# A change to a kernel

A Trainium2 kernel in raw Bass. Each change is traced through the code before it is run; then its result is given, and at the end why.

## The inputs

From the reference program:

~~~python
kernel_name = 'mk_flamingo_gated_d1_seqx_r4_7b8cae'
~~~

The reference program's inputs, by name, type and shape:

~~~text
x: float32 [4, 512, 512]
ctx_1024: float32 [4, 512, 256]
g_xattn: float32 [1]
g_ffn: float32 [1]
L0_xattn_Wq: float32 [128, 256]
L0_xattn_bq: float32 [128]
L0_xattn_Wk: float32 [128, 256]
L0_xattn_bk: float32 [128]
L0_ffn_weight: float32 [512, 512]
L0_ffn_gamma: float32 [512]
L0_ffn_beta: float32 [512]
L0_ffn_ln_weight: float32 [512]
L0_ffn_ln_bias: float32 [512]
~~~

## The kernel

This version passes the check below. Parts that the changes do not touch are left out, as marked.

~~~python
import concourse.bass as bass
from concourse import mybir
from contextlib import ExitStack
def flamingo_block_kernel(nc, x, x_t, ctx_t, g_xattn, g_ffn, wq_t, bq, wk_t, bk,
                          weight_t, gamma, beta, ln_weight, ln_bias_t, out):
    f32 = mybir.dt.float32
    f32r = mybir.dt.float32r
    ALU = mybir.AluOpType
    ACT = mybir.ActivationFunctionType
    AX = mybir.AxisListType
    P = 128
    B, L, N = x.shape
    C = ctx_t.shape[1]
    D = wq_t.shape[1]
    T = L // P
    KN = N // P
    KC = C // P
    EPS = 1e-5
    WARM = 7
    HALF = T // 2
    es = ExitStack()
    with es:
        def sb(name, shape, dt=f32):
            return es.enter_context(nc.sbuf_tensor(name, shape, dt))
        def pb(name, shape):
            return es.enter_context(nc.psum_tensor(name, shape, f32))
        def sem(name):
            return es.enter_context(nc.semaphore(name))
# ... lines 29 to 42 left out
        lnb_col = sb("lnb_col", [P, KN])
        lnb = sb("lnb", [P, KN, P], f32r)
        gates = sb("gates", [P, 2])
        tanh_g = sb("tanh_g", [P, 2])
        w_maxes = sb("w_maxes", [P, KN])
        w_max = sb("w_max", [P, 1])
        w_scale = sb("w_scale", [P, 1])
# ... lines 50 to 55 left out
        x_sb = sb("x_sb", [P, T, N])
# ... lines 57 to 70 left out
        mv1 = sb("mv1", [P, T, 2])
        unread = sb("unread", [P, 2, N])
        neg_mean1 = sb("neg_mean1", [P, T])
        sq_sum1 = sb("sq_sum1", [P, T])
        var1 = sb("var1", [P, T])
        rstd1 = sb("rstd1", [P, T])
        y_scale = sb("y_scale", [P, T])
        y_bias = sb("y_bias", [P, T])
        st2 = sb("st2", [P, T, 6])
        mv2 = sb("mv2", [P, T, 2])
        var2 = sb("var2", [P, T])
        rstd2 = sb("rstd2", [P, T])
        x1 = sb("x1", [P, T, N])
        zw = sb("zw", [P, T, N])
# ... lines 85 to 89 left out
        ps_y = [pb(f"ps_y{i}", [P, L]) for i in range(2)]
# ... lines 91 to 95 left out
        gates_in = sem("gates_in")
# ... lines 97 to 100 left out
        x_in = [sem(f"x_in{t}") for t in range(T)]
        xt_in = [sem(f"xt_in{t}") for t in range(T)]
        out_stored = [sem(f"out_stored{t}") for t in range(T)]
        ident_done = sem("ident_done")
        tanh_done = sem("tanh_done")
# ... lines 106 to 110 left out
        lnb_done = sem("lnb_done")
# ... lines 112 to 136 left out
        mean1_done = sem("mean1_done")
        square1_done = sem("square1_done")
        var1_done = sem("var1_done")
        scale1_done = sem("scale1_done")
        x_biased = sem("x_biased")
        later_zeroed = sem("later_zeroed")
        rstd1_done = sem("rstd1_done")
        ln1_done = sem("ln1_done")
        x1_done = sem("x1_done")
        stat1 = sem("stat1")
        stat2 = sem("stat2")
        rstd2_done = sem("rstd2_done")
        zw_done = sem("zw_done")
        x1b_done = sem("x1b_done")
        out_done = sem("out_done")
        last_out_done = sem("last_out_done")
        last_stored = sem("last_stored")
        STAT2 = 2 * T + 2
        block = es.enter_context(nc.Block())
        score_first = (ps_score[0], ps_score[1], ps_turn[0], ps_turn[1])
        prob_first = (ps_score[0], ps_score[1], ps_ffn[0], ps_y[1])
# ... lines 158 to 160 left out
        half_bank = (ps_ffn[T % 2], ps_score[0])
        def is_first(b):
            return b == 0
        def prob_bank(b, t):
            return (prob_first if is_first(b) else prob_later)[t]
        def score_bank(b, t):
            return score_first[t] if is_first(b) else ps_score[t % 2]
        @block.sync
        def _(sp):
            def load_ctx(b):
                for k in range(KC):
                    sp.dma_start(ctx_sb[:, b, k, :], ctx_t[b, k * P:(k + 1) * P, :]).then_inc(ctx_in[b][k], 16)
            def load_xt(b, t):
                sp.dma_start(xt_raw[:, t, :, :], x_t[b, t, :, :, :]).then_inc(xt_in[t], 16)
            def load_x(b, t):
                sp.dma_start(x_sb[:, t, :], x[b, t * P:(t + 1) * P, :]).then_inc(x_in[t], 16)
            def store(b, t):
                sp.wait_ge(out_done, T * b + t + 1)
                sp.dma_start(out[b, t * P:(t + 1) * P, :], x1[:, t, :]).then_inc(out_stored[t], 16)
            for t in range(T):
                sp.sem_inc(out_stored[t], 16)
            sp.dma_start(wq_sb[:, :, :], wq_t.rearrange("(k p) d -> p k d", p=P)).then_inc(wq_in, 16)
            load_ctx(0)
            sp.dma_start(wk_sb[:, :, :], wk_t.rearrange("(k p) d -> p k d", p=P)).then_inc(wk_in, 16)
            load_ctx(1)
            for b in range(2, B):
                load_ctx(b)
            for t in range(T):
                load_x(0, t)
            for t in range(T):
                load_xt(0, t)
            for k in range(KN):
# ... lines 193 to 196 left out
            def load_next(b, t):
                sp.wait_ge(x1_done, T * b + t + 1)
                load_x(b + 1, t)
                sp.wait_ge(xt_lo_done, T * b + t + 1)
                load_xt(b + 1, t)
# ... lines 202 to 231 left out
        def _(pe):
            def project(b, j):
                if proj_bank[b] is ps_turn:
                    pe.wait_ge(exp_done, T)
                bank = proj_bank[b][j]
                if b == 0 or (b, j) == (1, 0):
                    for k in range(KC):
                        if j == 0:
                            pe.wait_ge(ctx_in[b][k], 16)
                        mm = pe.matmul(bank[:, :], (wq_sb, wk_sb)[j][:, k, :], ctx_sb[:, b, k, :],
                                       start=(k == 0), stop=(k == KC - 1))
                    mm.then_inc(proj_ready, 1)
                    return
                w_hi, w_lo = ((wq_hi, wq_lo), (wk_hi, wk_lo))[j]
                i = b - 1
                pe.wait_ge(w_lo_done, 2)
                pe.wait_ge(ctx_hi_done[i], 1)
                for n, (lhs, rhs) in enumerate(((w_hi, ctx_hi), (w_lo, ctx_hi), (w_hi, ctx_lo))):
                    if n == 2:
                        pe.wait_ge(ctx_lo_done, i + 1)
                    for k in range(KC):
                        mm = pe.matmul(bank[:, :], lhs[:, k, :], rhs[:, i, k, :],
                                       start=(n == 0 and k == 0), stop=(n == 2 and k == KC - 1))
                mm.then_inc(proj_ready, 1)
            def scores(b, t):
                if t == 0:
                    pe.wait_ge(proj_lo, 2 * (b + 1))
                if not is_first(b) and t >= 2:
                    pe.wait_ge(exp_done, T * b + t - 1)
                for i, (lhs, rhs) in enumerate(((q_hi, k_hi), (q_hi, k_lo), (q_lo, k_hi))):
                    mm = pe.matmul(score_bank(b, t)[:, :], lhs[:, b, t * P:(t + 1) * P], rhs[:, b, :],
                                   start=(i == 0), stop=(i == 2))
                mm.then_inc(score_ready, 1)
            def turn(bank, src, ready):
                for k in range(KN):
                    mm = pe.transpose(bank[:, k * P:(k + 1) * P], src[:, k * P:(k + 1) * P], ident[:, :])
                mm.then_inc(ready, 1)
            def turn_prob(b, t):
                pe.wait_ge(prob_done, T * b + t + 1)
                if is_first(b):
                    if t >= 2:
                        pe.wait_ge(proj_lo, (5, 4)[t - 2])
                elif t < 2:
                    pe.wait_ge(exp_done, T * b + t + 3)
                else:
                    pe.wait_ge(x1_done, T * (b - 1) + t + 1)
                turn(prob_bank(b, t), prob[:, t, :], pt_ready)
            def turn_ffn(b, t):
                pe.wait_ge(zw_done, T * b + t + 1)
                turn(ps_turn[t % 2], zw[:, t, :], zt_ready)
            def attend(b, t):
# ... lines 283 to 285 left out
                        pe.wait_ge(pt_lo_done, T * b + 3)
                pe.wait_ge(xt_hi_done, T * b + t + 1)
                if t >= 2:
                    pe.wait_ge(x1_done, T * b + t - 1)
                for i, (lhs, rhs) in enumerate(((xt_hi, pt_hi), (xt_lo, pt_hi), (xt_hi, pt_lo))):
                    if i == 1:
                        pe.wait_ge(xt_lo_done, T * b + t + 1)
# ... lines 293 to 298 left out
            def feed(b, t):
                pe.wait_ge(zt_hi_done, T * b + t + 1)
                pe.wait_ge(ffn_evac, T * b + max(t, 1))
                if is_first(b) and t == 1:
                    pe.wait_ge(scale_done, 1)
                for i, lhs in enumerate((zt_hi, zt_lo)):
                    if i == 1:
                        pe.wait_ge(zt_lo_done, T * b + t + 1)
                    for k in range(KN):
                        mm = pe.matmul(ps_ffn[(t + 1) % 2][:, :], lhs[:, t % 2, k, :], w_sign[:, k, :],
                                       start=(k == 0 and i == 0), stop=(k == KN - 1 and i == 1))
                mm.then_inc(ffn_ready, 1)
            def spread_max():
                pe.wait_ge(wmax_done, KN + 1)
                pe.wait_ge(ffn_evac, 1)
                pe.transpose(ps_ffn[0][:, :P], w_max[:, 0:1].broadcast_to([P, P]), ident[:, :])\
                  .then_inc(max_spread, 1)
            def back(b):
                scores(b + 1, 0)
                attend(b, 1)
                scores(b + 1, 1)
                turn_ffn(b, 0)
                attend(b, 2)
                turn_ffn(b, 1)
                scores(b + 1, 2)
                scores(b + 1, 3)
                if is_first(b):
                    spread_max()
                feed(b, 0)
                attend(b, 3)
                turn_ffn(b, 2)
                turn_prob(b + 1, 0)
                turn_prob(b + 1, 1)
                turn_prob(b + 1, 2)
                feed(b, 1)
                turn_prob(b + 1, 3)
                feed(b, 2)
                turn_ffn(b, 3)
                attend(b + 1, 0)
                feed(b, 3)
# ... lines 339 to 363 left out
            project(0, 0)
            pe.wait_ge(wk_in, 16)
            project(0, 1)
            for t in range(T):
                scores(0, t)
            project(1, 0)
            project(1, 1)
            project(2, 0)
            project(2, 1)
# ... lines 373 to 380 left out
            pe.wait_ge(sign_done, 1)
            pe.wait_ge(lnb_done, 2)
            for k in range(KN):
                mm = pe.matmul(ps_ffn[0][:, :], lnb[:, k, :], w_sign[:, k, :],
# ... lines 385 to 390 left out
        def _(act):
            act.wait_ge(half_done, 1)
            nc.scalar.activation(table_in[:, :], neg_half[:, :], ACT.Tanh).then_inc(table_done, 1)
            act.wait_ge(table_done, 1)
            act.dma_start(bqk[:, 0:1], bq.rearrange("(p a) -> p a", a=1)).then_inc(bias_in, 16)
            act.dma_start(bqk[:, 1:2], bk.rearrange("(p a) -> p a", a=1)).then_inc(bias_in, 16)
            act.dma_start(gates[:, 0:1], g_xattn.rearrange("(a n) -> a n", a=1).broadcast_to([P, 1]))\
               .then_inc(gates_in, 16)
            act.dma_start(gates[:, 1:2], g_ffn.rearrange("(a n) -> a n", a=1).broadcast_to([P, 1]))\
               .then_inc(gates_in, 16)
            act.dma_start(lnb_col[:, :], ln_bias_t[:, :]).then_inc(gates_in, 16)
            def round_qk(b, j):
                dst = (q_hi, k_hi)[j][:, b, :]
                act.wait_ge(proj_ready, 2 * b + j + 1)
                nc.scalar.activation(dst, proj_bank[b][j][:, :], ACT.Identity,
                                     bias=bqk[:, j:j + 1]).then_inc(proj_hi, 1)
            def round_ctx(b):
                for k in range(KC):
                    act.wait_ge(ctx_in[b][k], 16)
                nc.scalar.activation(ctx_hi[:, b - 1, :, :], ctx_sb[:, b, :, :], ACT.Copy)\
                         .then_inc(ctx_hi_done[b - 1], 1)
            def exps(b, t):
                act.wait_ge(max_done, T * b + t + 1)
                nc.scalar.activation(prob[:, t, :], score_bank(b, t)[:, :], ACT.Exp,
                                     bias=neg_max[:, t:t + 1], accum_out=row_sum[:, t:t + 1])\
                         .then_inc(exp_done, 1)
            def normalise(b, t):
                act.wait_ge(inv_done, T * b + t + 1)
                nc.scalar.activation(prob[:, t, :], prob[:, t, :], ACT.Copy,
                                     scale=row_inv[:, t:t + 1]).then_inc(prob_done, 1)
            def split_xt(b, t):
                act.wait_ge(xt_in[t], 16 * (b + 1))
                act.wait_ge(y_ready, T * (b - 1) + t + 1)
                nc.scalar.activation(xt_hi[:, t, :, :], xt_raw[:, t, :, :], ACT.Copy)\
                         .then_inc(xt_hi_done, 1)
            def stats_x(b, t):
                act.wait_ge(x_in[t], 16 * (b + 1))
                nc.scalar.activation(unread[:, 0, :], x_sb[:, t, :], ACT.Copy, scale=-1.0 / N,
                                     accum_out=neg_mean1[:, t:t + 1]).then_inc(mean1_done, 1)
                act.wait_ge(mean1_done, HALF * (b - 1) + t + 1)
                if t > 0:
                    act.wait_ge(square1_done, HALF * (b - 1) + t)
                nc.scalar.activation(unread[:, 1, :], x_sb[:, t, :], ACT.Square, bias=neg_mean1[:, t:t + 1],
                                     accum_out=sq_sum1[:, t:t + 1]).then_inc(square1_done, 1)
            def bias_x(b):
                act.wait_ge(ln1_done, 2 * b + 1)
                for t in range(T):
                    nc.scalar.activation(x_sb[:, t, :], x_sb[:, t, :], ACT.Identity,
                                         bias=y_bias[:, t:t + 1]).then_inc(x_biased, 1)
            def turned_prob_hi(b, t):
                act.wait_ge(pt_ready, T * b + t + 1)
                nc.scalar.activation(pt_hi[:, :, t * P:(t + 1) * P],
                                     prob_bank(b, t)[:, :].rearrange("p (k m) -> p k m", k=KN), ACT.Copy)\
                         .then_inc(pt_hi_done, 1)
            def turned_ffn_hi(b, t):
                act.wait_ge(zt_ready, T * b + t + 1)
                nc.scalar.activation(zt_hi[:, t % 2, :, :],
                                     ps_turn[t % 2][:, :].rearrange("p (k m) -> p k m", k=KN), ACT.Copy)\
                         .then_inc(zt_hi_done, 1)
            def back(b):
                exps(b + 1, 0)
                stats_x(b + 1, 0)
                exps(b + 1, 1)
                normalise(b + 1, 0)
                turned_ffn_hi(b, 0)
                normalise(b + 1, 1)
                turned_ffn_hi(b, 1)
                exps(b + 1, 2)
                exps(b + 1, 3)
                normalise(b + 1, 2)
                normalise(b + 1, 3)
                split_xt(b + 1, 0)
                turned_ffn_hi(b, 2)
                turned_prob_hi(b + 1, 0)
                turned_prob_hi(b + 1, 1)
                turned_prob_hi(b + 1, 2)
                stats_x(b + 1, 1)
                turned_prob_hi(b + 1, 3)
                split_xt(b + 1, 1)
                split_xt(b + 1, 2)
                turned_ffn_hi(b, 3)
                split_xt(b + 1, 3)
                bias_x(b + 1)
            for arrived, w, hi in ((wq_in, wq_sb, wq_hi), (wk_in, wk_sb, wk_hi)):
                act.wait_ge(arrived, 16)
                nc.scalar.activation(hi[:, :, :], w[:, :, :], ACT.Copy).then_inc(w_hi_done, 1)
            act.wait_ge(bias_in, 16 * 2)
            round_qk(0, 0)
            round_qk(0, 1)
            exps(0, 0)
            round_ctx(2)
            exps(0, 1)
            exps(0, 2)
            round_qk(1, 0)
            exps(0, 3)
            act.wait_ge(gates_in, 16 * 3)
            nc.scalar.activation(tanh_g[:, :], gates[:, :], ACT.Tanh).then_inc(tanh_done, 1)
            nc.scalar.activation(lnb[:, :, :P // 2], lnb_col[:, :].unsqueeze(2).broadcast_to([P, KN, P // 2]),
                                 ACT.Copy).then_inc(lnb_done, 1)
            round_qk(1, 1)
            normalise(0, 0)
            normalise(0, 1)
# ... lines 493 to 499 left out
            for k in range(KN):
                act.wait_ge(w_in[k], 16)
            nc.scalar.activation(w_sign[:, :, :], w_raw[:, :, :], ACT.Sign).then_inc(sign_done, 1)
            round_qk(3, 1)
            bias_x(0)
            act.wait_ge(xt_hi_done, HALF)
            for t in range(HALF, T):
                act.wait_ge(xt_in[t], 16)
                nc.scalar.activation(xt_hi[:, t, :, :], xt_raw[:, t, :, :], ACT.Copy).then_inc(xt_hi_done, 1)
            act.wait_ge(rows_in, 48)
            nc.scalar.activation(shift[:, :], shift[:, :], ACT.Copy, scale=tanh_g[:, 1:2])\
                     .then_inc(shift_done, 1)
            act.wait_ge(ffn_ready, 1)
            nc.scalar.activation(shift_h[:, :], ps_ffn[0][:, :], ACT.Copy).then_inc(ffn_evac, 1)
            for b in range(B - 1):
                back(b)
            for t in range(T):
                turned_ffn_hi(B - 1, t)
        @block.vector
        def _(dve):
            def row_max(b, t):
                dve.wait_ge(score_ready, T * b + t + 1)
                nc.vector.tensor_reduce(neg_max[:, t:t + 1], score_bank(b, t)[:, :], AX.X, ALU.max,
                                        negate=True).then_inc(max_done, 1)
            def invert(b, t):
                dve.wait_ge(exp_done, T * b + t + 1)
                nc.vector.reciprocal(row_inv[:, t:t + 1], row_sum[:, t:t + 1]).then_inc(inv_done, 1)
            def rest_qk(b, j):
                dst = (q_lo, k_lo)[j][:, b, :]
                hi = (q_hi, k_hi)[j][:, b, :]
                dve.wait_ge(proj_hi, 2 * b + j + 1)
                nc.vector.scalar_tensor_tensor(out=dst, in0=proj_bank[b][j][:, :], scalar=bqk[:, j:j + 1],
                                               in1=hi.bitcast(f32), op0=ALU.add, op1=ALU.subtract)\
                         .then_inc(proj_lo, 1)
            def round_ctx(b):
                for k in range(KC):
                    dve.wait_ge(ctx_in[b][k], 16)
                nc.vector.tensor_copy(ctx_hi[:, b - 1, :, :], ctx_sb[:, b, :, :]).then_inc(ctx_hi_done[b - 1], 1)
            def stats_x(b, tiles):
                for t in tiles:
                    dve.wait_ge(x_in[t], 16 * (b + 1))
                    nc.vector.bn_stats(st1[:, t, :], x_sb[:, t, :]).then_inc(stat1, 1)
                dve.drain()
                for t in tiles:
                    nc.vector.bn_aggr(mv1[:, t, :], st1[:, t, :]).then_inc(stat1, 1)
            def var_x(b):
                first = is_first(b)
                cols = slice(0 if first else HALF, T)
                if not first:
                    dve.wait_ge(square1_done, HALF * b)
                    nc.vector.tensor_scalar(var1[:, :HALF], sq_sum1[:, :HALF], 1.0 / N, EPS,
                                            ALU.mult, ALU.add).then_inc(var1_done, 1)
                dve.wait_ge(stat1, 2 * T + 2 * HALF * b)
                nc.vector.tensor_scalar(var1[:, cols], mv1[:, cols, 1], EPS, None, ALU.add)\
                         .then_inc(var1_done, 1)
            def scale_x(b):
                first = is_first(b)
                cols = slice(0 if first else HALF, T)
                dve.wait_ge(rstd1_done, b + 1)
                nc.vector.tensor_scalar(y_scale[:, :], rstd1[:, :], tanh_g[:, 0:1], None, ALU.mult)\
                         .then_inc(scale1_done, 1)
                dve.wait_ge(scale1_done, b + 1)
                if not first:
                    nc.vector.tensor_tensor(y_bias[:, :HALF], neg_mean1[:, :HALF], y_scale[:, :HALF],
                                            ALU.mult).then_inc(ln1_done, 1)
                nc.vector.scalar_tensor_tensor(out=y_bias[:, cols], in0=mv1[:, cols, 0], scalar=-1.0,
                                               in1=y_scale[:, cols], op0=ALU.mult, op1=ALU.mult)\
                         .then_inc(ln1_done, 1)
            def add_y(b, t):
                dve.wait_ge(out_stored[t], 16 * (b + 1))
                dve.wait_ge(x_biased, T * b + t + 1)
                dve.wait_ge(y_ready, T * b + t + 1)
                nc.vector.scalar_tensor_tensor(out=x1[:, t, :], in0=ps_y[t % 2][:, :],
                                               scalar=y_scale[:, t:t + 1], in1=x_sb[:, t, :],
                                               op0=ALU.mult, op1=ALU.add).then_inc(x1_done, 1)
            def mean_x1(b, t):
                dve.wait_ge(x1_done, T * b + t + 1)
                nc.vector.bn_stats(st2[:, t, :], x1[:, t, :]).then_inc(stat2, 1)
                dve.drain()
                nc.vector.bn_aggr(mv2[:, t, :], st2[:, t, :]).then_inc(stat2, 1)
            def centre(b, t):
                dve.wait_ge(stat2, STAT2 * b + 2 * t + 2 + t // HALF)
                nc.vector.scalar_tensor_tensor(out=zw[:, t, :], in0=x1[:, t, :], scalar=mv2[:, t, 0:1],
                                               in1=ln_w[:, :], op0=ALU.subtract, op1=ALU.mult)\
                         .then_inc(zw_done, 1)
            def var_both(b, half):
                cols = slice(half * HALF, (half + 1) * HALF)
                nc.vector.tensor_scalar(var2[:, cols], mv2[:, cols, 1], 1.0 + EPS, EPS * EPS,
                                        ALU.mult, ALU.add).then_inc(stat2, 1)
            def turned_prob_lo(b, t):
                dve.wait_ge(pt_hi_done, T * b + t + 1)
                cols = slice(t * P, (t + 1) * P)
                nc.vector.tensor_tensor(pt_lo[:, :, cols], prob_bank(b, t)[:, :].rearrange("p (k m) -> p k m", k=KN),
                                        pt_hi[:, :, cols].bitcast(f32), ALU.subtract).then_inc(pt_lo_done, 1)
            def turned_ffn_lo(b, t):
                dve.wait_ge(zt_hi_done, T * b + t + 1)
                nc.vector.tensor_tensor(zt_lo[:, t % 2, :, :],
                                        ps_turn[t % 2][:, :].rearrange("p (k m) -> p k m", k=KN),
                                        zt_hi[:, t % 2, :, :].bitcast(f32), ALU.subtract).then_inc(zt_lo_done, 1)
            def scale_ffn(b, t):
                dve.wait_ge(ffn_ready, 1 + T * b + t + 1)
                if b == 0 and t == 0:
                    dve.wait_ge(gain_done, 1)
                if t % HALF == 0:
                    dve.wait_ge(rstd2_done, 2 * b + t // HALF + 1)
                if t >= 2:
                    dve.wait_ge(out_done, T * b + t - 1)
                nc.vector.scalar_tensor_tensor(out=ffn[:, t % 2, :], in0=ps_ffn[(t + 1) % 2][:, :],
                                               scalar=rstd2[:, t:t + 1], in1=gain[:, :],
                                               op0=ALU.mult, op1=ALU.mult).then_inc(ffn_evac, 1)
            def back(b):
                row_max(b + 1, 0)
                if is_first(b):
                    weight_max(2)
                else:
                    mean_x1(b, 0)
                    centre(b, 0)
                add_y(b, 1)
                invert(b + 1, 0)
                row_max(b + 1, 1)
                mean_x1(b, 1)
                centre(b, 1)
                invert(b + 1, 1)
                var_both(b, 0)
                if is_first(b):
                    weight_max(3)
                    dve.wait_ge(wmax_done, KN)
                    nc.vector.tensor_reduce(w_max[:, :], w_maxes[:, :], AX.X, ALU.max).then_inc(wmax_done, 1)
                turned_ffn_lo(b, 0)
                add_y(b, 2)
                row_max(b + 1, 2)
                turned_ffn_lo(b, 1)
                row_max(b + 1, 3)
                if is_first(b):
                    dve.wait_ge(max_spread, 1)
                    nc.vector.tensor_reduce(w_scale[:, :], ps_ffn[0][:, :P], AX.X, ALU.max).then_inc(scale_done, 1)
                mean_x1(b, 2)
                invert(b + 1, 2)
                centre(b, 2)
                invert(b + 1, 3)
                stats_x(b + 1, (2,))
                add_y(b, 3)
                mean_x1(b, 3)
                turned_ffn_lo(b, 2)
                scale_ffn(b, 0)
                turned_prob_lo(b + 1, 0)
                centre(b, 3)
                var_both(b, 1)
                turned_prob_lo(b + 1, 1)
                turned_prob_lo(b + 1, 2)
                turned_prob_lo(b + 1, 3)
                stats_x(b + 1, (3,))
                var_x(b + 1)
                scale_ffn(b, 1)
                turned_ffn_lo(b, 3)
                scale_x(b + 1)
                scale_ffn(b, 2)
                add_y(b + 1, 0)
                scale_ffn(b, 3)
            def weight_max(k):
                dve.wait_ge(w_in[k], 16)
                nc.vector.tensor_reduce(w_maxes[:, k:k + 1], w_raw[:, k, :], AX.X, ALU.max,
                                        apply_absolute_value=True).then_inc(wmax_done, 1)
            def last(b):
                mean_x1(b, 0)
                centre(b, 0)
                add_y(b, 1)
                mean_x1(b, 1)
                centre(b, 1)
                var_both(b, 0)
                add_y(b, 2)
                turned_ffn_lo(b, 0)
                mean_x1(b, 2)
                centre(b, 2)
                add_y(b, 3)
                turned_ffn_lo(b, 1)
                mean_x1(b, 3)
                centre(b, 3)
                var_both(b, 1)
                scale_ffn(b, 0)
                turned_ffn_lo(b, 2)
                scale_ffn(b, 1)
# ... lines 682 to 689 left out
                for h, cols in enumerate(halves):
                    dve.wait_ge(ffn_ready, 1 + T * b + t + 1 + h)
                    nc.vector.scalar_tensor_tensor(out=ffn[:, 2, cols], in0=half_bank[h][:, cols],
                                                   scalar=rstd2[:, t:t + 1], in1=gain[:, cols],
                                                   op0=ALU.mult, op1=ALU.mult).then_inc(ffn_evac, 1)
                dve.wait_ge(x1b_done, T * b + t + 1)
                for h, cols in enumerate(halves):
                    dve.wait_ge(ffn_evac, 1 + T * b + t + 1 + h)
                    nc.vector.tensor_tensor(x1[:, t, cols], x1[:, t, cols], ffn[:, 2, cols], ALU.add)\
                             .then_inc(last_out_done, 1)
            nc.vector.memset(q_lo[:, B - 1, :].bitcast(f32), 0.0).then_inc(later_zeroed, 1)
            for j, (w, hi, lo) in enumerate(((wq_sb, wq_hi, wq_lo), (wk_sb, wk_hi, wk_lo))):
                dve.wait_ge(w_hi_done, j + 1)
                nc.vector.tensor_tensor(lo[:, :, :], w[:, :, :], hi[:, :, :].bitcast(f32), ALU.subtract)\
                         .then_inc(w_lo_done, 1)
            dve.wait_ge(bias_in, 16 * 2)
            rest_qk(0, 0)
            rest_qk(0, 1)
            round_ctx(1)
            for t in range(T):
                row_max(0, t)
            round_ctx(3)
            stats_x(0, (0,))
            stats_x(0, (1,))
            stats_x(0, (2,))
            for t in range(3):
                invert(0, t)
            invert(0, 3)
            rest_qk(1, 0)
            rest_qk(1, 1)
            stats_x(0, (3,))
            var_x(0)
            rest_qk(2, 0)
            weight_max(0)
            rest_qk(2, 1)
            for t in range(T):
                turned_prob_lo(0, t)
            dve.wait_ge(tanh_done, 1)
            scale_x(0)
            rest_qk(3, 0)
            rest_qk(3, 1)
            add_y(0, 0)
# ... lines 732 to 739 left out
        def _(pool):
            def split_xt(b, t):
                pool.wait_ge(xt_hi_done, T * b + t + 1)
                nc.gpsimd.tensor_tensor(xt_lo[:, t, :, :], xt_raw[:, t, :, :],
                                        xt_hi[:, t, :, :].bitcast(f32), ALU.subtract).then_inc(xt_lo_done, 1)
            def rest_ctx(b):
                pool.wait_ge(ctx_hi_done[b - 1], 1)
                nc.gpsimd.tensor_tensor(ctx_lo[:, b - 1, :, :], ctx_sb[:, b, :, :],
                                        ctx_hi[:, b - 1, :, :].bitcast(f32), ALU.subtract)\
                         .then_inc(ctx_lo_done, 1)
            def add_shift(b, t):
                pool.wait_ge(zw_done, T * b + t + 1)
                nc.gpsimd.tensor_tensor(x1[:, t, :], x1[:, t, :], shift[:, :], ALU.add).then_inc(x1b_done, 1)
            def add_ffn(b, t):
                pool.wait_ge(ffn_evac, 1 + T * b + t + 1)
                pool.wait_ge(x1b_done, T * b + t + 1)
                nc.gpsimd.tensor_tensor(x1[:, t, :], x1[:, t, :], ffn[:, t % 2, :], ALU.add)\
                         .then_inc(out_done, 1)
            def power1(b):
                pool.wait_ge(var1_done, 2 * b + 1)
                nc.gpsimd.tensor_tensor(rstd1[:, :], var1[:, :], neg_half[:, :], ALU.pow)\
                         .then_inc(rstd1_done, 1)
            def power2(b, half):
                pool.wait_ge(stat2, STAT2 * b + (half + 1) * (2 * HALF + 1))
                cols = slice(half * HALF, (half + 1) * HALF)
                nc.gpsimd.tensor_tensor(rstd2[:, cols], var2[:, cols], neg_half[:, cols], ALU.pow)\
                         .then_inc(rstd2_done, 1)
            def back(b):
                add_shift(b, 0)
                add_shift(b, 1)
                if b > 0:
                    power2(b, 0)
                split_xt(b + 1, 0)
                add_shift(b, 2)
                add_ffn(b, 0)
                add_shift(b, 3)
                power2(b, 1)
                power1(b + 1)
                split_xt(b + 1, 1)
                add_ffn(b, 1)
                split_xt(b + 1, 2)
                add_ffn(b, 2)
                split_xt(b + 1, 3)
                add_ffn(b, 3)
            def last(b):
                add_shift(b, 0)
                add_shift(b, 1)
                power2(b, 0)
                add_shift(b, 2)
                power2(b, 1)
                add_ffn(b, 0)
                add_ffn(b, 1)
                add_shift(b, 3)
            nc.gpsimd.memset(neg_half[:, :], -0.5).then_inc(half_done, 1)
            nc.gpsimd.memset(q_hi[:, B - 1, :].bitcast(f32), 0.0).then_inc(later_zeroed, 1)
            nc.gpsimd.memset(ident[:, :], 0.0).then_inc(ident_done, 1)
            pool.wait_ge(ident_done, 1)
            nc.gpsimd.affine_select(out=ident[:, :], in_=ident[:, :], compare_op=ALU.not_equal, fill=1.0,
                                    base=0, pattern=[[-1, P]], channel_multiplier=1).then_inc(ident_done, 1)
            rest_ctx(1)
            rest_ctx(2)
            pool.wait_ge(lnb_done, 1)
            nc.gpsimd.tensor_tensor(lnb[:, :, P // 2:], lnb_col[:, :].unsqueeze(2).broadcast_to([P, KN, P // 2]),
                                    lnb[:, :, :P // 2].bitcast(f32), ALU.subtract).then_inc(lnb_done, 1)
            rest_ctx(3)
            for t in range(HALF):
                pool.wait_ge(xt_in[t], 16)
                nc.gpsimd.tensor_copy(xt_hi[:, t, :, :], xt_raw[:, t, :, :]).then_inc(xt_hi_done, 1)
                split_xt(0, t)
                if t == 0:
                    pool.wait_ge(half_done, 1)
                    power1(0)
            for t in range(HALF, T):
                split_xt(0, t)
            pool.wait_ge(ffn_evac, 1)
            pool.wait_ge(swap_in, 32)
            nc.gpsimd.tensor_tensor(shift_h[:, :], shift_h[:, :], h_swap[:, :], ALU.add).then_inc(shift_done, 1)
            power2(0, 0)
            pool.wait_ge(scale_done, 1)
            pool.wait_ge(tanh_done, 1)
            nc.gpsimd.tensor_tensor(w_scale[:, :], w_scale[:, :], tanh_g[:, 1:2], ALU.mult)\
                     .then_inc(scale_done, 1)
            pool.wait_ge(rows_in, 48)
            pool.wait_ge(scale_done, 2)
            nc.gpsimd.tensor_tensor(gain[:, :], gain[:, :], w_scale[:, 0:1].broadcast_to([P, N]), ALU.mult)\
                     .then_inc(gain_done, 1)
            pool.wait_ge(gain_done, 1)
            pool.wait_ge(shift_done, 2)
            nc.gpsimd.tensor_tensor(shift_h[:, :], shift_h[:, :], gain[:, :], ALU.mult).then_inc(shift_done, 1)
            pool.wait_ge(shift_done, 3)
            nc.gpsimd.tensor_tensor(shift[:, :], shift[:, :], shift_h[:, :], ALU.add).then_inc(shift_done, 1)
            pool.wait_ge(shift_done, 4)
            for b in range(B - 1):
                back(b)
            last(B - 1)
def kernel(x, ctx_1024, g_xattn, g_ffn, L0_xattn_Wq, L0_xattn_bq, L0_xattn_Wk, L0_xattn_bk,
# ... lines 836 to 841 left out
    B, L, N = x.shape
    P = 128
# ... lines 844 to 862 left out
    for name, a in feeds.items():
        a = _np.ascontiguousarray(a)
        arrays[f"in_{name}_dram"] = a
        args.append(nc.dram_tensor(f"in_{name}_dram", a.shape, _mybir.dt.from_np(a.dtype),
                                   kind="ExternalInput").ap())
    out = nc.dram_tensor("out_dram", (B, L, N), _mybir.dt.from_np(x.dtype), kind="ExternalOutput").ap()
# ... lines 869 to 872 left out
~~~

## The check

Each version is built for the chip and then run in the instruction-level simulator with its race detector on. The run must end, and the outputs must be finite and agree with the reference within bounds. A version can fail by a data race, a semaphore race, a deadlock, NaN or inf, wrong values, a read of memory that it has not written, or a refusal by the build. The simulator fills memory that was never written with NaN and refuses most reads of bytes that still belong to an earlier tile.

## Change 1, to the kernel above

~~~diff
--- before.py
+++ after.py
@@ -43,7 +43,7 @@
         lnb_col = sb("lnb_col", [P, KN])
         lnb = sb("lnb", [P, KN, P], f32r)
         gates = sb("gates", [P, 2])
-        tanh_g = sb("tanh_g", [P, 2])
+        tanh_g = sb("tanh_g", [P, 3])
         w_maxes = sb("w_maxes", [P, KN])
         w_max = sb("w_max", [P, 1])
         w_scale = sb("w_scale", [P, 1])
@@ -75,6 +75,7 @@
         var1 = sb("var1", [P, T])
         rstd1 = sb("rstd1", [P, T])
         y_scale = sb("y_scale", [P, T])
+        y_back = sb("y_back", [P, T])
         y_bias = sb("y_bias", [P, T])
         st2 = sb("st2", [P, T, 6])
         mv2 = sb("mv2", [P, T, 2])
@@ -137,10 +138,11 @@
         mean1_done = sem("mean1_done")
         square1_done = sem("square1_done")
         var1_done = sem("var1_done")
+        power1_done = sem("power1_done")
         scale1_done = sem("scale1_done")
-        x_biased = sem("x_biased")
+        x1_moved = sem("x1_moved")
         later_zeroed = sem("later_zeroed")
-        rstd1_done = sem("rstd1_done")
+        var2_done = sem("var2_done")
         ln1_done = sem("ln1_done")
         x1_done = sem("x1_done")
         stat1 = sem("stat1")
@@ -151,7 +153,7 @@
         out_done = sem("out_done")
         last_out_done = sem("last_out_done")
         last_stored = sem("last_stored")
-        STAT2 = 2 * T + 2
+        STAT2 = 2 * T
         block = es.enter_context(nc.Block())
         score_first = (ps_score[0], ps_score[1], ps_turn[0], ps_turn[1])
         prob_first = (ps_score[0], ps_score[1], ps_ffn[0], ps_y[1])
@@ -183,10 +185,10 @@
             load_ctx(0)
             sp.dma_start(wk_sb[:, :, :], wk_t.rearrange("(k p) d -> p k d", p=P)).then_inc(wk_in, 16)
             load_ctx(1)
+            for t in range(T):
+                load_x(0, t)
             for b in range(2, B):
                 load_ctx(b)
-            for t in range(T):
-                load_x(0, t)
             for t in range(T):
                 load_xt(0, t)
             for k in range(KN):
@@ -274,7 +276,8 @@
                 elif t < 2:
                     pe.wait_ge(exp_done, T * b + t + 3)
                 else:
-                    pe.wait_ge(x1_done, T * (b - 1) + t + 1)
+                    pe.wait_ge(zw_done, T * (b - 1) + t + 1)
+                    pe.wait_ge(x1_moved, T * (b - 1) + t + 1)
                 turn(prob_bank(b, t), prob[:, t, :], pt_ready)
             def turn_ffn(b, t):
                 pe.wait_ge(zw_done, T * b + t + 1)
@@ -286,7 +289,8 @@
                         pe.wait_ge(pt_lo_done, T * b + 3)
                 pe.wait_ge(xt_hi_done, T * b + t + 1)
                 if t >= 2:
-                    pe.wait_ge(x1_done, T * b + t - 1)
+                    pe.wait_ge(zw_done, T * b + t - 1)
+                    pe.wait_ge(x1_moved, T * b + t - 1)
                 for i, (lhs, rhs) in enumerate(((xt_hi, pt_hi), (xt_lo, pt_hi), (xt_hi, pt_lo))):
                     if i == 1:
                         pe.wait_ge(xt_lo_done, T * b + t + 1)
@@ -364,9 +368,9 @@
             project(0, 0)
             pe.wait_ge(wk_in, 16)
             project(0, 1)
+            project(1, 0)
             for t in range(T):
                 scores(0, t)
-            project(1, 0)
             project(1, 1)
             project(2, 0)
             project(2, 1)
@@ -432,11 +436,12 @@
                     act.wait_ge(square1_done, HALF * (b - 1) + t)
                 nc.scalar.activation(unread[:, 1, :], x_sb[:, t, :], ACT.Square, bias=neg_mean1[:, t:t + 1],
                                      accum_out=sq_sum1[:, t:t + 1]).then_inc(square1_done, 1)
-            def bias_x(b):
-                act.wait_ge(ln1_done, 2 * b + 1)
-                for t in range(T):
-                    nc.scalar.activation(x_sb[:, t, :], x_sb[:, t, :], ACT.Identity,
-                                         bias=y_bias[:, t:t + 1]).then_inc(x_biased, 1)
+            def move_x1(b, t):
+                act.wait_ge(x1_done, T * b + t + 1)
+                act.wait_ge(ln1_done, 2 * (b + 1))
+                act.wait_ge(out_stored[t], 16 * (b + 1))
+                nc.scalar.activation(x1[:, t, :], ps_y[t % 2][:, :], ACT.Identity,
+                                     bias=y_bias[:, t:t + 1]).then_inc(x1_moved, 1)
             def turned_prob_hi(b, t):
                 act.wait_ge(pt_ready, T * b + t + 1)
                 nc.scalar.activation(pt_hi[:, :, t * P:(t + 1) * P],
@@ -448,17 +453,21 @@
                                      ps_turn[t % 2][:, :].rearrange("p (k m) -> p k m", k=KN), ACT.Copy)\
                          .then_inc(zt_hi_done, 1)
             def back(b):
+                move_x1(b, 0)
                 exps(b + 1, 0)
                 stats_x(b + 1, 0)
+                move_x1(b, 1)
                 exps(b + 1, 1)
                 normalise(b + 1, 0)
                 turned_ffn_hi(b, 0)
                 normalise(b + 1, 1)
+                move_x1(b, 2)
                 turned_ffn_hi(b, 1)
                 exps(b + 1, 2)
                 exps(b + 1, 3)
                 normalise(b + 1, 2)
                 normalise(b + 1, 3)
+                move_x1(b, 3)
                 split_xt(b + 1, 0)
                 turned_ffn_hi(b, 2)
                 turned_prob_hi(b + 1, 0)
@@ -470,23 +479,23 @@
                 split_xt(b + 1, 2)
                 turned_ffn_hi(b, 3)
                 split_xt(b + 1, 3)
-                bias_x(b + 1)
             for arrived, w, hi in ((wq_in, wq_sb, wq_hi), (wk_in, wk_sb, wk_hi)):
                 act.wait_ge(arrived, 16)
                 nc.scalar.activation(hi[:, :, :], w[:, :, :], ACT.Copy).then_inc(w_hi_done, 1)
             act.wait_ge(bias_in, 16 * 2)
             round_qk(0, 0)
+            act.wait_ge(gates_in, 16 * 3)
+            nc.scalar.activation(tanh_g[:, 0:2], gates[:, :], ACT.Tanh).then_inc(tanh_done, 1)
+            nc.scalar.activation(tanh_g[:, 2:3], gates[:, 0:1], ACT.Tanh, scale=-1.0).then_inc(tanh_done, 1)
             round_qk(0, 1)
+            nc.scalar.activation(lnb[:, :, :P // 2], lnb_col[:, :].unsqueeze(2).broadcast_to([P, KN, P // 2]),
+                                 ACT.Copy).then_inc(lnb_done, 1)
+            round_qk(1, 0)
+            round_ctx(2)
             exps(0, 0)
-            round_ctx(2)
             exps(0, 1)
             exps(0, 2)
-            round_qk(1, 0)
             exps(0, 3)
-            act.wait_ge(gates_in, 16 * 3)
-            nc.scalar.activation(tanh_g[:, :], gates[:, :], ACT.Tanh).then_inc(tanh_done, 1)
-            nc.scalar.activation(lnb[:, :, :P // 2], lnb_col[:, :].unsqueeze(2).broadcast_to([P, KN, P // 2]),
-                                 ACT.Copy).then_inc(lnb_done, 1)
             round_qk(1, 1)
             normalise(0, 0)
             normalise(0, 1)
@@ -501,7 +510,6 @@
                 act.wait_ge(w_in[k], 16)
             nc.scalar.activation(w_sign[:, :, :], w_raw[:, :, :], ACT.Sign).then_inc(sign_done, 1)
             round_qk(3, 1)
-            bias_x(0)
             act.wait_ge(xt_hi_done, HALF)
             for t in range(HALF, T):
                 act.wait_ge(xt_in[t], 16)
@@ -513,8 +521,14 @@
             nc.scalar.activation(shift_h[:, :], ps_ffn[0][:, :], ACT.Copy).then_inc(ffn_evac, 1)
             for b in range(B - 1):
                 back(b)
-            for t in range(T):
-                turned_ffn_hi(B - 1, t)
+            move_x1(B - 1, 0)
+            move_x1(B - 1, 1)
+            turned_ffn_hi(B - 1, 0)
+            move_x1(B - 1, 2)
+            turned_ffn_hi(B - 1, 1)
+            move_x1(B - 1, 3)
+            turned_ffn_hi(B - 1, 2)
+            turned_ffn_hi(B - 1, 3)
         @block.vector
         def _(dve):
             def row_max(b, t):
@@ -542,50 +556,25 @@
                 dve.drain()
                 for t in tiles:
                     nc.vector.bn_aggr(mv1[:, t, :], st1[:, t, :]).then_inc(stat1, 1)
-            def var_x(b):
-                first = is_first(b)
-                cols = slice(0 if first else HALF, T)
-                if not first:
-                    dve.wait_ge(square1_done, HALF * b)
-                    nc.vector.tensor_scalar(var1[:, :HALF], sq_sum1[:, :HALF], 1.0 / N, EPS,
-                                            ALU.mult, ALU.add).then_inc(var1_done, 1)
-                dve.wait_ge(stat1, 2 * T + 2 * HALF * b)
-                nc.vector.tensor_scalar(var1[:, cols], mv1[:, cols, 1], EPS, None, ALU.add)\
-                         .then_inc(var1_done, 1)
-            def scale_x(b):
-                first = is_first(b)
-                cols = slice(0 if first else HALF, T)
-                dve.wait_ge(rstd1_done, b + 1)
-                nc.vector.tensor_scalar(y_scale[:, :], rstd1[:, :], tanh_g[:, 0:1], None, ALU.mult)\
-                         .then_inc(scale1_done, 1)
-                dve.wait_ge(scale1_done, b + 1)
-                if not first:
-                    nc.vector.tensor_tensor(y_bias[:, :HALF], neg_mean1[:, :HALF], y_scale[:, :HALF],
-                                            ALU.mult).then_inc(ln1_done, 1)
-                nc.vector.scalar_tensor_tensor(out=y_bias[:, cols], in0=mv1[:, cols, 0], scalar=-1.0,
-                                               in1=y_scale[:, cols], op0=ALU.mult, op1=ALU.mult)\
-                         .then_inc(ln1_done, 1)
             def add_y(b, t):
-                dve.wait_ge(out_stored[t], 16 * (b + 1))
-                dve.wait_ge(x_biased, T * b + t + 1)
+                dve.wait_ge(x_in[t], 16 * (b + 1))
+                dve.wait_ge(ln1_done, 2 * (b + 1))
                 dve.wait_ge(y_ready, T * b + t + 1)
-                nc.vector.scalar_tensor_tensor(out=x1[:, t, :], in0=ps_y[t % 2][:, :],
+                nc.vector.scalar_tensor_tensor(out=ps_y[t % 2][:, :], in0=ps_y[t % 2][:, :],
                                                scalar=y_scale[:, t:t + 1], in1=x_sb[:, t, :],
                                                op0=ALU.mult, op1=ALU.add).then_inc(x1_done, 1)
             def mean_x1(b, t):
                 dve.wait_ge(x1_done, T * b + t + 1)
-                nc.vector.bn_stats(st2[:, t, :], x1[:, t, :]).then_inc(stat2, 1)
+                nc.vector.bn_stats(st2[:, t, :], ps_y[t % 2][:, :]).then_inc(stat2, 1)
                 dve.drain()
+                if t % HALF == 0 and b > 0:
+                    dve.wait_ge(var2_done, 2 * b + t // HALF - 1)
                 nc.vector.bn_aggr(mv2[:, t, :], st2[:, t, :]).then_inc(stat2, 1)
             def centre(b, t):
-                dve.wait_ge(stat2, STAT2 * b + 2 * t + 2 + t // HALF)
-                nc.vector.scalar_tensor_tensor(out=zw[:, t, :], in0=x1[:, t, :], scalar=mv2[:, t, 0:1],
+                dve.wait_ge(stat2, STAT2 * b + 2 * t + 2)
+                nc.vector.scalar_tensor_tensor(out=zw[:, t, :], in0=ps_y[t % 2][:, :], scalar=mv2[:, t, 0:1],
                                                in1=ln_w[:, :], op0=ALU.subtract, op1=ALU.mult)\
                          .then_inc(zw_done, 1)
-            def var_both(b, half):
-                cols = slice(half * HALF, (half + 1) * HALF)
-                nc.vector.tensor_scalar(var2[:, cols], mv2[:, cols, 1], 1.0 + EPS, EPS * EPS,
-                                        ALU.mult, ALU.add).then_inc(stat2, 1)
             def turned_prob_lo(b, t):
                 dve.wait_ge(pt_hi_done, T * b + t + 1)
                 cols = slice(t * P, (t + 1) * P)
@@ -620,7 +609,6 @@
                 mean_x1(b, 1)
                 centre(b, 1)
                 invert(b + 1, 1)
-                var_both(b, 0)
                 if is_first(b):
                     weight_max(3)
                     dve.wait_ge(wmax_done, KN)
@@ -644,15 +632,12 @@
                 scale_ffn(b, 0)
                 turned_prob_lo(b + 1, 0)
                 centre(b, 3)
-                var_both(b, 1)
                 turned_prob_lo(b + 1, 1)
                 turned_prob_lo(b + 1, 2)
                 turned_prob_lo(b + 1, 3)
                 stats_x(b + 1, (3,))
-                var_x(b + 1)
                 scale_ffn(b, 1)
                 turned_ffn_lo(b, 3)
-                scale_x(b + 1)
                 scale_ffn(b, 2)
                 add_y(b + 1, 0)
                 scale_ffn(b, 3)
@@ -666,7 +651,6 @@
                 add_y(b, 1)
                 mean_x1(b, 1)
                 centre(b, 1)
-                var_both(b, 0)
                 add_y(b, 2)
                 turned_ffn_lo(b, 0)
                 mean_x1(b, 2)
@@ -675,7 +659,6 @@
                 turned_ffn_lo(b, 1)
                 mean_x1(b, 3)
                 centre(b, 3)
-                var_both(b, 1)
                 scale_ffn(b, 0)
                 turned_ffn_lo(b, 2)
                 scale_ffn(b, 1)
@@ -703,29 +686,26 @@
                 nc.vector.tensor_tensor(lo[:, :, :], w[:, :, :], hi[:, :, :].bitcast(f32), ALU.subtract)\
                          .then_inc(w_lo_done, 1)
             dve.wait_ge(bias_in, 16 * 2)
+            round_ctx(1)
             rest_qk(0, 0)
+            stats_x(0, (0,))
             rest_qk(0, 1)
-            round_ctx(1)
+            stats_x(0, (1,))
             for t in range(T):
                 row_max(0, t)
-            round_ctx(3)
-            stats_x(0, (0,))
-            stats_x(0, (1,))
             stats_x(0, (2,))
             for t in range(3):
                 invert(0, t)
+            round_ctx(3)
             invert(0, 3)
             rest_qk(1, 0)
             rest_qk(1, 1)
             stats_x(0, (3,))
-            var_x(0)
             rest_qk(2, 0)
             weight_max(0)
             rest_qk(2, 1)
             for t in range(T):
                 turned_prob_lo(0, t)
-            dve.wait_ge(tanh_done, 1)
-            scale_x(0)
             rest_qk(3, 0)
             rest_qk(3, 1)
             add_y(0, 0)
@@ -748,20 +728,45 @@
                                         ctx_hi[:, b - 1, :, :].bitcast(f32), ALU.subtract)\
                          .then_inc(ctx_lo_done, 1)
             def add_shift(b, t):
-                pool.wait_ge(zw_done, T * b + t + 1)
+                pool.wait_ge(x1_moved, T * b + t + 1)
                 nc.gpsimd.tensor_tensor(x1[:, t, :], x1[:, t, :], shift[:, :], ALU.add).then_inc(x1b_done, 1)
             def add_ffn(b, t):
                 pool.wait_ge(ffn_evac, 1 + T * b + t + 1)
                 pool.wait_ge(x1b_done, T * b + t + 1)
                 nc.gpsimd.tensor_tensor(x1[:, t, :], x1[:, t, :], ffn[:, t % 2, :], ALU.add)\
                          .then_inc(out_done, 1)
-            def power1(b):
+            def scale_x(b):
+                first = is_first(b)
+                cols = slice(0 if first else HALF, T)
+                if not first:
+                    pool.wait_ge(square1_done, HALF * b)
+                    nc.gpsimd.tensor_scalar(var1[:, :HALF], sq_sum1[:, :HALF], 1.0 / N, EPS,
+                                            ALU.mult, ALU.add).then_inc(var1_done, 1)
+                pool.wait_ge(stat1, 2 * T + 2 * HALF * b)
+                nc.gpsimd.tensor_scalar(var1[:, cols], mv1[:, cols, 1], 1.0, EPS, ALU.mult, ALU.add)\
+                         .then_inc(var1_done, 1)
                 pool.wait_ge(var1_done, 2 * b + 1)
                 nc.gpsimd.tensor_tensor(rstd1[:, :], var1[:, :], neg_half[:, :], ALU.pow)\
-                         .then_inc(rstd1_done, 1)
+                         .then_inc(power1_done, 1)
+                pool.wait_ge(power1_done, b + 1)
+                if not first:
+                    pool.wait_ge(x1_moved, T * b)
+                nc.gpsimd.tensor_tensor(y_scale[:, :], rstd1[:, :], tanh_g[:, 0:1].broadcast_to([P, T]),
+                                        ALU.mult).then_inc(ln1_done, 1)
+                nc.gpsimd.tensor_tensor(y_back[:, :], rstd1[:, :], tanh_g[:, 2:3].broadcast_to([P, T]),
+                                        ALU.mult).then_inc(scale1_done, 1)
+                pool.wait_ge(scale1_done, 2 * b + 1)
+                if not first:
+                    nc.gpsimd.tensor_tensor(y_bias[:, :HALF], neg_mean1[:, :HALF], y_scale[:, :HALF], ALU.mult)\
+                             .then_inc(scale1_done, 1)
+                nc.gpsimd.tensor_tensor(y_bias[:, cols], mv1[:, cols, 0], y_back[:, cols], ALU.mult)\
+                         .then_inc(ln1_done, 1)
             def power2(b, half):
-                pool.wait_ge(stat2, STAT2 * b + (half + 1) * (2 * HALF + 1))
+                pool.wait_ge(stat2, STAT2 * b + (half + 1) * 2 * HALF)
                 cols = slice(half * HALF, (half + 1) * HALF)
+                nc.gpsimd.tensor_scalar(var2[:, cols], mv2[:, cols, 1], 1.0 + EPS, EPS * EPS,
+                                        ALU.mult, ALU.add).then_inc(var2_done, 1)
+                pool.wait_ge(var2_done, 2 * b + half + 1)
                 nc.gpsimd.tensor_tensor(rstd2[:, cols], var2[:, cols], neg_half[:, cols], ALU.pow)\
                          .then_inc(rstd2_done, 1)
             def back(b):
@@ -774,7 +779,7 @@
                 add_ffn(b, 0)
                 add_shift(b, 3)
                 power2(b, 1)
-                power1(b + 1)
+                scale_x(b + 1)
                 split_xt(b + 1, 1)
                 add_ffn(b, 1)
                 split_xt(b + 1, 2)
@@ -808,7 +813,8 @@
                 split_xt(0, t)
                 if t == 0:
                     pool.wait_ge(half_done, 1)
-                    power1(0)
+                    pool.wait_ge(tanh_done, 2)
+                    scale_x(0)
             for t in range(HALF, T):
                 split_xt(0, t)
             pool.wait_ge(ffn_evac, 1)
@@ -816,7 +822,7 @@
             nc.gpsimd.tensor_tensor(shift_h[:, :], shift_h[:, :], h_swap[:, :], ALU.add).then_inc(shift_done, 1)
             power2(0, 0)
             pool.wait_ge(scale_done, 1)
-            pool.wait_ge(tanh_done, 1)
+            pool.wait_ge(tanh_done, 2)
             nc.gpsimd.tensor_tensor(w_scale[:, :], w_scale[:, :], tanh_g[:, 1:2], ALU.mult)\
                      .then_inc(scale_done, 1)
             pool.wait_ge(rows_in, 48)
~~~

### Trace

1. The diff, in order.
- `tanh_g` grows to 3 columns; `y_back` [P, T] is new.
- Semaphores: `power1_done`, `x1_moved` and `var2_done` replace `x_biased` and `rstd1_done`. `STAT2` becomes 2T = 8.
- SP: `load_x(0, t)` moves ahead of `load_ctx(2..)`.
- PE: `turn_prob` and `attend` wait on `zw_done` and `x1_moved` instead of `x1_done`. `project(1, 0)` moves ahead of `scores(0, t)`.
- ACT: `bias_x` goes and `move_x1` (`ps_y` to `x1`) arrives. The tanh, `lnb` and `round_qk(1, 0)` work is issued earlier, and a third tanh column is added.
- DVE: `var_x`, `scale_x` and `var_both` go. `add_y` writes `ps_y` in place, and `mean_x1` and `centre` read it. The opening is reordered.
- Pool: `add_shift` waits on `x1_moved`. `scale_x` replaces `power1`, `power2` computes `var2`, and the `tanh_done` waits become 2.

2. Tanh columns. `tanh_g[:, 0:2]` and `tanh_g[:, 2:3]` are both written on ACT, each adding 1 to `tanh_done`. Pool waits for 2 before `scale_x(0)`. Column 2 is tanh(-g), so `y_back` = -rstd·tanh(g) and mean·`y_back` is the wanted bias. For later batches the first half uses `neg_mean1`·`y_scale`, with the same sign. The arithmetic agrees.

3. Opening order: can moving `project(1, 0)` lock PE? It waits on `ctx_in[1][k]`, which SP loads with no wait ahead. It would wait for `exp_done` only if `proj_bank[1]` were `ps_turn`. The definition of `proj_bank` is left out. `turn_prob(0, 3)` writes `ps_y[1]` behind `proj_lo` 4, which is the evacuation of (1, 1), so `proj_bank[1]` appears to be `ps_y`. No lock follows from the printed lines.

4. Does Pool reach the end of `scale_x(0)`? It waits for `stat1` 8, given by four `stats_x(0, ...)` calls on DVE. DVE passes `rest_qk(1, 1)` first, which needs `project(1, 1)` and so `ctx_lo_done` 1. Pool issues `rest_ctx(1)` before `scale_x(0)`. `lnb_done` 1 and `ctx_hi_done` come from ACT ahead of anything that needs `ln1_done`. No circle here.

5. `stat2` counts. Each `mean_x1` adds 2, so tile t of batch b ends at 8b + 2t + 2, which is `centre`'s wait. `power2` waits for 8b + 4 and 8b + 8, the ends of tiles 1 and 3. `var2_done` adds 1 per half: `power2(1, 0)` brings 3 and waits for 2·1 + 0 + 1 = 3. `mean_x1(1, 0)` waits for 1 and `mean_x1(1, 2)` for 2, from `power2(0, 0)` and `power2(0, 1)`. These agree, and the overwriting of `mv2` is covered.

6. `ps_y` reuse. `add_y` has one PSUM input and an fp32 PSUM output, which is legal on VectorE. PE overwrites the bank for t = 2 only after `zw_done` T·b + 1 and `x1_moved` T·b + 1, the last DVE and ACT readers of tile 0. `move_x1` waits for `x1_done`, `ln1_done` 2(b + 1) and `out_stored`, so its inputs are written and `x1` is free.
A doubt remains. `move_x1(b, t)` and `mean_x1(b, t)` both start from `x1_done`, so ACT and DVE may read one bank together. The Trainium skill's PSUM page says that two engines in one bank and quadrant collide even as two reads. No byte is changed by either reader; whether the race detector reports read against read is not settled by the code. It is possible, and depends on timing.

7. `var1_done` in Pool's `scale_x`. Batch 0 adds 1 and waits for 1. Batch 1 adds 2, reaching 3, and waits for 2·1 + 1 = 3. Batch 3 reaches 7 and waits for 7. Both increments stand before the wait. `power1_done` adds 1 per batch and waits for b + 1. Good.

8. `ln1_done`: the `y_scale` line adds 1 and the last `y_bias` line adds 1, so batch b ends at 2(b + 1), as `add_y` and `move_x1` require.

9. `scale1_done`: is its wait reachable in the same way? The incrementing lines are `y_back` (`.then_inc(scale1_done, 1)`) and, only under `if not first`, `y_bias[:, :HALF]`. Between them stands `pool.wait_ge(scale1_done, 2 * b + 1)`.
- b = 0: `y_back` brings 1 and the wait asks for 1. It passes. The conditional line is skipped, so the batch ends at 1.
- b = 1: `y_back` brings 2 and the wait asks for 3. The increment that would bring 3 is the `y_bias[:, :HALF]` line, issued on this same queue after the wait.
- b = 2 would ask for 5 with at most 4 present.
`y_scale` adds to `ln1_done`, not here. The old DVE increment of `scale1_done` was in the removed `scale_x`, and no other printed line touches the semaphore. Pool therefore stands at this wait for ever in `scale_x(1)`.

10. Is `scale_x(1)` reached? B is at least 4, by `round_ctx(3)` and `round_qk(3, 1)`, so `back(0)` runs on Pool. It calls `scale_x(b + 1)` after `power2(0, 1)`. Its earlier waits close: `square1_done` 2 from ACT's two `stats_x(1, ...)`, `stat1` 12 from DVE's `stats_x(1, (2,))` and `(3,)`, and `x1_moved` 4 from `move_x1(0, 3)`. So the stall is met, at `scale1_done` = 2.

11. Consequences. `ln1_done` stops at 3. DVE's `add_y(1, 0)` waits for 4, and so do ACT's `move_x1(1, 0)` calls. Pool's `split_xt(1, 1)` and `add_ffn(0, 1)` stand behind the stall, so `out_done` stops and SP's `store` waits too. Nothing left can raise `scale1_done`.

12. Weighing. The shared bank read of step 6 is a timing matter and changes no data. The count of step 9 fails on every schedule, in the second batch, at a wait whose only remaining increment lies behind it. Parts of `attend`, `kernel` and `last` are left out and do not bear on this count. The forecast is a hang in `scale_x(1)` on Pool.

Verdict before the run: it deadlocks (chance of passing: 3 in 100).

### Result

The version failed with a data race.

~~~text
PsumBankConflict: PSUM bank conflict (core 0): Activation READ(ps_y0) and the earlier DVE READ(ps_y0) both use PSUM bank 4, partitions 0-31, and nothing orders them: the earlier instruction is DVE instruction #37 and engine Activation is only synchronized with DVE instructions through #35.
Prior Instruction I-1309 : DVE BNStats wait:S[x1_done]>=1 out=[dt.float32@st2_set:[[24, 128], [1, 6]]] in=[dt.float32@ps_y0_set:[[512, 128], [1, 512]]]  update:S[stat2]++1
Current Instruction I-1002 : ACT Activation wait:S[out_stored0]>=16 out=[dt.float32@x1_set:[[2048, 128], [1, 512]]] in=[dt.float32@ps_y0_set:[[512, 128], [1, 512]], dt.float32@y_bias_set:[[4, 128], [1, 1]], 1, 0] func=ActivationFunctionType.Identity  update:S[x1_moved]++1
~~~

## Trying a fix

The message is the shared bank read that step 6 left open: the DVE `BNStats` of `mean_x1(0, 0)` and the Activation of `move_x1(0, 0)` both read `ps_y0`, bank 4, and both hang from `x1_done` 1 alone. `centre` has the same exposure. Step 9's count on `scale1_done` is a second, certain fault. A repair has to order the two readers and move that wait behind both increments of the batch.

~~~diff
--- before.py
+++ after.py
@@ -566,4 +566,5 @@
             def mean_x1(b, t):
                 dve.wait_ge(x1_done, T * b + t + 1)
+                dve.wait_ge(x1_moved, T * b + t + 1)
                 nc.vector.bn_stats(st2[:, t, :], ps_y[t % 2][:, :]).then_inc(stat2, 1)
                 dve.drain()
@@ -756,8 +757,9 @@
                 nc.gpsimd.tensor_tensor(y_back[:, :], rstd1[:, :], tanh_g[:, 2:3].broadcast_to([P, T]),
                                         ALU.mult).then_inc(scale1_done, 1)
-                pool.wait_ge(scale1_done, 2 * b + 1)
+                pool.wait_ge(ln1_done, 2 * b + 1)
                 if not first:
                     nc.gpsimd.tensor_tensor(y_bias[:, :HALF], neg_mean1[:, :HALF], y_scale[:, :HALF], ALU.mult)\
                              .then_inc(scale1_done, 1)
+                pool.wait_ge(scale1_done, 2 * b + 1)
                 nc.gpsimd.tensor_tensor(y_bias[:, cols], mv1[:, cols, 0], y_back[:, cols], ALU.mult)\
                          .then_inc(ln1_done, 1)
~~~

With `x1_moved` awaited in `mean_x1`, both DVE reads of a tile follow the ACT read, and PE already waits for both before reuse. `scale1_done` now reaches 1, 3, 5 and 7 ahead of its wait, and `ln1_done` stands at 2b + 1 when Pool asks for it. In `back` and `last`, each `move_x1` precedes what the later DVE lines produce, so no circle shows. The risk is DVE's left-out opening, or another race hidden so far. Chance of passing: 77 in 100.

The patched version passed the check.

The pass confirms both repairs together on the simulator; the patched version was not run on a chip, and no hunk was tested alone, the added `ln1_done` wait included. It cures the bank conflict and keeps the change, giving up any overlap of DVE's statistics with ACT's evacuation of a tile. "both hang from `x1_done` 1 alone" is false: `move_x1` also waits for `ln1_done` and `out_stored`; neither orders it against `mean_x1`. "A repair has to" move the `scale1_done` wait is too strict: left in its place, with the count lowered to 2b for every batch after the first, it would ask only for increments already issued.

## Why change 1 failed

Two engines may not be in one PSUM bank and quadrant together, reads against reads included; the rule is on the Trainium skill's PSUM page. Before the change `mean_x1` and `centre` read `x1` in SBUF, and ACT did not evacuate `ps_y` for them.

The count has its own rule: a wait on an engine's own queue may ask only for increments issued ahead of it or raised elsewhere.

If the reads overlap on a chip, that page says `PSUM_COLLISION` is raised and colliding readers mostly get wrong data.

The trace in hindsight. Step 6 found the exact pair and let it go: "No byte is changed by either reader; whether the race detector reports read against read is not settled by the code." The PSUM page that it cited includes reads against reads and says that the readers mostly get wrong data. Step 12 repeated this with "changes no data" and ranked the pair below the hang. Step 6's "depends on timing" and step 12's "a timing matter" hold for a collision on a chip, but not for this check, which reports that nothing orders the two reads.

The order of meeting was also missed: `move_x1(0, 0)` belongs to batch 0, while step 9's stall lies in `scale_x(1)`, which itself waits for `x1_moved` 4.

Step 9's count is right, though no run reached the stall. In the patched version the wait for 2b + 1 stands behind the conditional line, so 3 have been issued when batch 1 asks for 3.

Step 4 is wrong to give every `ctx_hi_done` to ACT: `round_ctx(1)` and `round_ctx(3)` are DVE's, and ACT gives only the one of `round_ctx(2)`. Both DVE calls stand ahead of `add_y(0, 0)`, DVE's first wait on `ln1_done`, so no circle follows.

To carry over. When a change makes a second engine access a PSUM bank and quadrant that another engine still uses, check that the completion of one engine's last access is waited for, directly or through a chain of waits, before the other's access, because two reads conflict too. A wait both readers share on the producer orders neither against the other.
